# A change to a kernel

A Trainium2 kernel in raw Bass. Each change is traced through the code before it is run; then its result is given, and at the end why.

## The inputs

From the reference program:

~~~python
kernel_name = 'mk_adj_ffn_d1_adj_r2_d35f52'
~~~

The reference program's inputs, by name, type and shape:

~~~text
x: float32 [512, 128]
adj: int32 [512, 512]
L0_gnn_h_neigh: float32 [512, 128]
L0_gnn_Wq: float32 [128, 128]
L0_gnn_bq: float32 [128]
L0_gnn_Wk: float32 [128, 128]
L0_gnn_bk: float32 [128]
L0_gnn_Wv: float32 [128, 128]
L0_gnn_bv: float32 [128]
L0_gnn_Wo: float32 [128, 128]
L0_gnn_bo: float32 [128]
L0_gnn_E: float32 [2, 128]
L0_ffn_route_id: int32 [64]
L0_ffn_Wi: float32 [256, 128]
L0_ffn_bi: float32 [256]
L0_ffn_Wr: float32 [2, 16, 256, 256]
L0_ffn_br: float32 [2, 16, 256]
L0_ffn_Ws: float32 [2, 1, 256, 256]
L0_ffn_bs: float32 [2, 1, 256]
L0_ffn_Wo: float32 [128, 256]
L0_ffn_bo: float32 [128]
~~~

## The kernel

This version passes the check below. Parts that the changes do not touch are left out, as marked.

~~~python
from contextlib import ExitStack
import numpy as np
import concourse.bass as bass
from concourse import mybir
ALU = mybir.AluOpType
ACT = mybir.ActivationFunctionType
F32 = mybir.dt.float32
BF16 = mybir.dt.bfloat16
I32 = mybir.dt.int32
F32R = mybir.dt.float32r
P = 128
N = 512
D = 128
C = N // P
H = 8
DH = D // H
HS = 32
HG = P // HS
G = H // HG
HID = 256
KH = HID // P
L = 2
E = 16
GR = 64
RPG = N // GR
PAIRS = E + C - 1
LAST = PAIRS - C + 1
EPS = 1e-5
NEG = -1e30
FLOOR = -1e15
TINY = 1e-30
BLOCKS = ((0, 0), (0, 1), (1, 0), (1, 1))
MROW = len(BLOCKS) * DH
SROWS = 96
MP = H // 2
UNITS = 2 * C
STEPS = MP * C
SLOTS = 6
MAXBANKS = 3
EXPBANK = 3
OUTBANK = 7
WPARTS = 4
EARLY = {}
LATE = {}
def _columns(table, fields):
    at = 0
    for name, width in fields:
        table[name] = (at, at + width)
        at += width
    return at
EARLY_W = _columns(EARLY, [("ident", P), ("wk", D), ("bk", 1), ("hnT", N), ("ET", 2), ("wq", D), ("bq", 1)])
LATE_W = _columns(LATE, [("wv", G * P), ("bv", G * P), ("wo", D), ("bo", D), ("iota", N), ("tile_of", N), ("ones", P),
                         ("row_no", C), ("group_of", C), ("in_group", 1), ("cap", 1), ("wi", HID), ("bi", KH),
                         ("ws", L * KH * HID), ("fwo", KH * D), ("fbo", D)])
RING = []
for _n in range(MP * UNITS):
    RING.append(("unit", _n))
# ... lines 58 to 60 left out
BANK_OF = {entry: _i % MAXBANKS for _i, entry in enumerate(RING)}
PER_STEP = 2
TURNS_BEFORE = [0, 5, 9]
ACCBANK = [4, 0]
def gnn_ffn_kernel(nc, x, early, late, adj, adjT, route_tok, route_row, br, bs, wr, out):
    with ExitStack() as ctx:
        def sb(name, shape, dt=F32):
            return ctx.enter_context(nc.sbuf_tensor(name, shape, dt))
        def sem(name):
            return ctx.enter_context(nc.semaphore(name))
        xs = sb("xs", [P, C, D])
        ea = sb("ea", [P, EARLY_W])
        la = sb("la", [P, LATE_W])
        with nc.sbuf_tensor("adj_i", [P, C, N], I32) as adj_i, nc.sbuf_tensor("adjT_i", [P, C, N], I32) as adjT_i:
            pass
        gather = sb("gather", [P, C, N], F32R)
        scatter = sb("scatter", [P, C, N], F32R)
# ... lines 78 to 87 left out
        msgT = sb("msgT", [P, N])
        q_part = sb("q_part", [P, 2, N], F32R)
        k_part = sb("k_part", [P, 2, N], F32R)
# ... lines 91 to 98 left out
        onT = sb("onT", [P, N])
        x_bo = sb("x_bo", [P, C, D])
        x2 = sb("x2", [P, C, D])
# ... lines 102 to 112 left out
        first = sb("first", [P, 1])
        past = sb("past", [P, N])
        pair_r = sb("pair_r", [P, N])
        onehot = sb("onehot", [P, N])
        turn = sb("turn", [1, 3, PAIRS])
        table = sb("table", [1, 2, PAIRS], I32)
        slot_d = sb("slot_d", [P, C, P])
        slot_r = sb("slot_r", [P, N])
        wsi = sb("wsi", [P, L, KH, HID])
        br_s = sb("br_s", [E, L * HID])
        bs_s = sb("bs_s", [E, L * HID])
        bias = sb("bias", [P, L * HID])
        with nc.sbuf_tensor("q_stack", [P, H, N], F32R) as q_stack, nc.sbuf_tensor("k_stack", [P, H, N], F32R) as k_stack:
            pass
        w = [sb("w1", [P, E * KH * HID])]
        w.insert(0, sb("w0", [P, E * KH * HID]))
        hT = [sb(f"hT{l}", [P, KH, N]) for l in range(L + 1)]
        with nc.sbuf_tensor("pT", [P, SLOTS, 2, N], F32) as pT:
# ... lines 131 to 136 left out
        ps = ctx.enter_context(nc.psum_tensor("ps", [P, 8, N], F32))
        def e_(name):
            a, b = EARLY[name]
            return ea[:, a:b]
        def l_(name):
            a, b = LATE[name]
            return la[:, a:b]
        ident = e_("ident")
        ws = l_("ws").rearrange("p (l k h) -> p l k h", l=L, k=KH)
        fwo = l_("fwo").rearrange("p (k d) -> p k d", k=KH)
        wi = l_("wi")
        def table_value(engine, row, i, below):
            return nc.values_load(table[0:1, row, i:i + 1], engines=(engine,), min_val=0, max_val=below - 1,
                                  skip_runtime_bounds_check_because="counts of windows and experts bound it")
        x_in = sem("x_in")
        early_in = sem("early_in")
        adj_in = sem("adj_in")
        adjT_in = sem("adjT_in")
        late_in = sem("late_in")
        route_in = sem("route_in")
        bias_in = sem("bias_in")
        w_in = [sem(f"w{l}_in") for l in range(L)]
        out_done = sem("out_done")
        dve_step = sem("dve_step")
        pool_step = sem("pool_step")
        var_ready = sem("var_ready")
        rstd_ready = sem("rstd_ready")
# ... lines 164 to 168 left out
        v_psum = sem("v_psum")
        v_ready = sem("v_ready")
# ... lines 171 to 174 left out
        stack_rows = sem("stack_rows")
        k_stacked = sem("k_stacked")
        q_stacked = sem("q_stacked")
# ... lines 178 to 195 left out
        attn_psum = sem("attn_psum")
        x_bo_ready = sem("x_bo_ready")
        x2_ready = sem("x2_ready")
# ... lines 199 to 201 left out
        past_ready = sem("past_ready")
        pair_psum = sem("pair_psum")
        pair_ready = sem("pair_ready")
        table_ready = sem("table_ready")
        onehot_ready = sem("onehot_ready")
        gather_ready = sem("gather_ready")
        slot_d_ready = sem("slot_d_ready")
        slot_r_psum = sem("slot_r_psum")
        slot_r_ready = sem("slot_r_ready")
        scatter_ready = sem("scatter_ready")
        wsi_ready = sem("wsi_ready")
        bias_ready = sem("bias_ready")
        zT_psum = sem("zT_psum")
        zT_ready = sem("zT_ready")
# ... lines 216 to 222 left out
        hT_ready = sem("hT_ready")
# ... lines 224 to 233 left out
        def _(sp):
            sp.dma_start(xs[:], x.rearrange("(c p) d -> p c d", p=P)).then_inc(x_in, 16)
            sp.dma_start(ea[:], early).then_inc(early_in, 16)
            sp.dma_start(adj_i[:], adj.rearrange("(c p) n -> p c n", p=P)).then_inc(adj_in, 16)
            sp.dma_start(adjT_i[:], adjT.rearrange("(c p) n -> p c n", p=P)).then_inc(adjT_in, 16)
            def stack(dst, src, side, signal):
                for n, parts in enumerate(BLOCKS):
                    sp.dma_start(dst[n * DH:(n + 1) * DH, :, :].bitcast(F32),
                                 src[:, parts[side], :].bitcast(F32)).then_inc(signal, 16)
            part = E // WPARTS * KH * HID
            def load_weights(l, n):
                sp.dma_start(w[l][:, n * part:(n + 1) * part], wr[l, :, n * part:(n + 1) * part]).then_inc(w_in[l], 16)
            sp.wait_ge(k_high, 1)
            sp.wait_ge(k_low, 1)
            stack(k_stack, k_part, 1, k_stacked)
            sp.wait_ge(q_high, 1)
            sp.wait_ge(q_low, 1)
            stack(q_stack, q_part, 0, q_stacked)
            sp.dma_start(la[:], late).then_inc(late_in, 16)
            sp.dma_start(route_t[:], route_tok).then_inc(route_in, 16)
            sp.dma_start(route_r[:], route_row.to_broadcast([P, GR])).then_inc(route_in, 16)
# ... lines 255 to 273 left out
        def _(pool):
            steps = [0]
            def link(ins):
                steps[0] += 1
                ins.then_inc(pool_step, 1)
                pool.wait_ge(pool_step, steps[0])
            link(nc.gpsimd.memset(half[:], -0.5))
            nc.gpsimd.memset(q_stack[MROW:SROWS, :, :].bitcast(F32), 0.0).then_inc(stack_rows, 1)
            pool.wait_ge(stack_rows, 1)
            pool.wait_ge(var_ready, 1)
            nc.gpsimd.tensor_tensor(rstd[:], var_eps[:], half[:], ALU.pow).then_inc(rstd_ready, 1)
            pool.wait_ge(rstd_ready, 1)
            nc.gpsimd.memset(k_stack[MROW:SROWS, :, :].bitcast(F32), -1.0).then_inc(stack_rows, 1)
            pool.wait_ge(stack_rows, 2)
            pool.wait_ge(early_in, 16)
            nc.gpsimd.tensor_copy(ident_b[:], ident).then_inc(ident_b_ready, 1)
            pool.wait_ge(adjT_in, 16)
# ... lines 291 to 296 left out
                ins = nc.gpsimd.tensor_tensor(x_bo[:, c, :], xs[:, c, :], l_("bo"), ALU.add)
            ins.then_inc(x_bo_ready, 1)
            for l in range(L):
                for k in range(KH):
                    for m in range(KH):
                        cols = slice(m * P, (m + 1) * P)
                        if m == k:
                            ins = nc.gpsimd.tensor_tensor(wsi[:, l, k, cols], ws[:, l, k, cols], ident, ALU.add)
                        else:
                            ins = nc.gpsimd.tensor_copy(wsi[:, l, k, cols], ws[:, l, k, cols])
            ins.then_inc(wsi_ready, 1)
            pool.wait_ge(bias_in, 32)
            link(nc.gpsimd.memset(bias[:], 0.0))
            nc.gpsimd.tensor_tensor(bias[0:E, :], br_s[:], bs_s[:], ALU.add).then_inc(bias_ready, 1)
            pool.wait_ge(bias_ready, 1)
            pool.wait_ge(slot_ready, 1)
            for c in range(C):
                ins = nc.gpsimd.tensor_scalar(slot_d[:, c, :], ident, slot[:, c:c + 1], None, ALU.mult)
            ins.then_inc(slot_d_ready, 1)
            for c in range(C):
                ins = nc.gpsimd.tensor_scalar(gather[:, c, :], l_("iota"), slot[:, c:c + 1], None, ALU.is_equal)
            ins.then_inc(gather_ready, 1)
            pool.wait_ge(slot_r_ready, 1)
            for c in range(C):
                a = LATE["row_no"][0] + c
                ins = nc.gpsimd.tensor_scalar(scatter[:, c, :], slot_r[:], la[:, a:a + 1], None, ALU.is_equal)
            ins.then_inc(scatter_ready, 1)
            pool.wait_ge(var_ready, 2)
            nc.gpsimd.tensor_tensor(rstd[:], var_eps[:], half[:], ALU.pow).then_inc(rstd_ready, 1)
            pool.wait_ge(x2_ready, 1)
            for c in range(C):
                ins = nc.gpsimd.tensor_tensor(x2_bo[:, c, :], x2[:, c, :], l_("fbo"), ALU.add)
            ins.then_inc(x2_bo_ready, 1)
        @block.scalar
        def _(act):
            act.preload_act_table(ACT.Exp)
            act.wait_ge(early_in, 16)
# ... lines 334 to 339 left out
            def maxima_high(p):
                act.wait_ge(m_psum, p + 1)
                nc.scalar.activation(m_part[:, p, 0, :], ps[0:UNITS, BANK_OF["turn", p], 0:P], ACT.Identity)\
                    .then_inc(m_high, 1)
            maxima_high(0)
            for s in range(STEPS):
                if s in TURNS_BEFORE:
                    maxima_high(TURNS_BEFORE.index(s) + 1)
                act.wait_ge(exp_psum, s + 1)
# ... lines 349 to 382 left out
        def _(dve):
            steps = [0]
            def link(ins):
                steps[0] += 1
                ins.then_inc(dve_step, 1)
                dve.wait_ge(dve_step, steps[0])
            def statistics(src):
                for c in range(C):
                    ins = nc.vector.bn_stats(stats[:, c, :], src[:, c, :])
                link(ins)
                for c in range(C):
                    ins = nc.vector.bn_aggr(mv[:, c, :], stats[:, c, :])
                link(ins)
                nc.vector.tensor_scalar(var_eps[:], mv[:, :, 1], EPS, None, ALU.add).then_inc(var_ready, 1)
            def normed(src, dst, c):
                return nc.vector.tensor_scalar(dst[:, c, :], src[:, c, :], mv[:, c, 0:1], rstd[:, c:c + 1],
                                               ALU.subtract, ALU.mult)
            dve.wait_ge(x_in, 16)
            statistics(xs)
            dve.wait_ge(early_in, 16)
            a = EARLY["ET"][0] + 1
# ... lines 404 to 416 left out
            def pair_max(p):
                for c in range(C):
                    for j in range(2):
                        n = p * UNITS + c * 2 + j
                        dve.wait_ge(max_psum, n + 1)
                        if n >= 2:
                            dve.wait_ge(max_read, n - 1)
                        nc.vector.tensor_tensor_reduce(junk[:, n % 2, :], ps[:, BANK_OF["unit", n], :], mask[:, c, :],
                                                       1.0, FLOOR, ALU.add, ALU.max,
                                                       maxima[:, p, j, c:c + 1]).then_inc(max_read, 1)
                        if p > 0 and c == 1 and j == 0:
                            maxima_low(p - 1)
            def maxima_low(p):
                dve.wait_ge(m_high, p + 1)
                nc.vector.tensor_tensor(m_part[:, p, 1, :], ps[0:UNITS, BANK_OF["turn", p], 0:P],
                                        m_part[:, p, 0, :].bitcast(F32), ALU.subtract).then_inc(m_low, 1)
            def values():
                dve.wait_ge(late_in, 16)
                dve.wait_ge(v_psum, 1)
                for b in range(2):
                    ins = nc.vector.tensor_tensor(
                        v[:, 2 * b:2 * b + 2, :], ps[:, EXPBANK + b, :].rearrange("p (a m) -> p a m", a=2),
                        l_("bv").unsqueeze(1).to_broadcast([P, 2, G * P]), ALU.add)
                ins.then_inc(v_ready, 1)
            def routing():
                dve.wait_ge(route_in, 32)
                dve.wait_ge(late_in, 16)
                nc.vector.scalar_tensor_tensor(key_r[:], route_r[:], float(GR), l_("iota")[:, 0:GR],
                                               ALU.mult, ALU.add)
                link(nc.vector.scalar_tensor_tensor(key_t[:], route_t[:], float(GR), l_("group_of"),
                                                    ALU.mult, ALU.add))
                for c in range(C):
                    ins = nc.vector.tensor_scalar(less[:, c, :], key_r[:], key_t[:, c:c + 1], None,
                                                  ALU.is_lt, ALU.add, accum_out=slot_g[:, c:c + 1])
                link(ins)
                nc.vector.tensor_scalar(slot[:], slot_g[:], float(RPG), l_("in_group"),
                                        ALU.mult, ALU.add).then_inc(slot_ready, 1)
                link(nc.vector.tensor_scalar(less[:, C, :], route_r[:, :], l_("row_no")[:, 0:1], None,
                                             ALU.is_le, ALU.add, accum_out=count[:, :]))
                link(nc.vector.tensor_scalar(first[:, :], count[:, :], float(RPG), l_("cap")[:, :],
                                             ALU.mult, ALU.min))
                nc.vector.tensor_scalar(past[:, :], l_("iota")[:, :], first[:, :], None,
                                        ALU.is_ge).then_inc(past_ready, 1)
            def pair_table():
                dve.wait_ge(pair_ready, 1)
                nc.vector.scalar_tensor_tensor(onehot[:], pair_r[:], l_("row_no")[:, 0:1],
                                               l_("tile_of"), ALU.subtract, ALU.is_equal)\
                    .then_inc(onehot_ready, 1)
                numbers = l_("iota")[0:1, 0:PAIRS]
                link(nc.vector.tensor_scalar(turn[:, 0, :], numbers, pair_r[0:1, P:P + 1], None, ALU.is_ge))
                link(nc.vector.scalar_tensor_tensor(turn[:, 1, :], numbers, pair_r[0:1, 2 * P:2 * P + 1],
                                                    turn[:, 0, :], ALU.is_ge, ALU.add))
                link(nc.vector.scalar_tensor_tensor(turn[:, 2, :], numbers, pair_r[0:1, 3 * P:3 * P + 1],
                                                    turn[:, 1, :], ALU.is_ge, ALU.add))
                nc.vector.tensor_tensor(table[:, 0, :], numbers, turn[:, 2, :], ALU.subtract).then_inc(table_ready, 1)
                nc.vector.tensor_copy(table[:, 1, :], turn[:, 2, :]).then_inc(table_ready, 1)
            def normalize(g):
                dve.wait_ge(o_psum, g + 1)
                o = ps[:, OUTBANK, :].rearrange("p (c j m) -> p c j m", c=C, j=HG)
                link(nc.vector.tensor_scalar(den[:, g], o[:, :, :, DH], TINY, None, ALU.max))
                link(nc.vector.reciprocal(rden[:, g], den[:, g]))
                on_g = on[:].rearrange("p c (g j d) -> p g c j d", g=G, j=HG)[:, g]
                for c in range(C):
                    ins = nc.vector.tensor_tensor(on_g[:, c], o[:, c, :, 0:DH],
                                                  rden[:, g, c].unsqueeze(2).to_broadcast([P, HG, DH]), ALU.mult)
                ins.then_inc(on_ready, 1)
            pair_max(0)
            pair_max(1)
            values()
            routing()
            pair_max(2)
            pair_max(3)
            maxima_low(3)
            normalize(0)
            pair_table()
            normalize(1)
            dve.wait_ge(attn_psum, 1)
            dve.wait_ge(x_bo_ready, 1)
            nc.vector.tensor_tensor(x2[:].rearrange("p c d -> p (c d)"), ps[:, 1, :],
                                    x_bo[:].rearrange("p c d -> p (c d)"), ALU.add).then_inc(x2_ready, 1)
            dve.wait_ge(x2_ready, 1)
            statistics(x2)
            dve.wait_ge(rstd_ready, 2)
            for c in range(C):
# ... lines 501 to 506 left out
            nc.vector.tensor_scalar(hT[0][:, 1, :], ps[:, 0, :], l_("bi")[:, 1:2], 0.0,
                                    ALU.add, ALU.max).then_inc(h0_dve, 1)
# ... lines 509 to 512 left out
                nc.vector.tensor_copy(hT[l + 1][:, :, t * P:(t + 1) * P],
                                      ps[:, ACCBANK[l] + t, HID:2 * HID].rearrange("p (k s) -> p k s", k=KH))\
                    .then_inc(hT_ready, 1)
            dve.wait_ge(table_ready, 2)
            for l in range(L):
                for i in range(PAIRS):
                    n = l * PAIRS + i
                    if l > 0 and i < C:
                        turned(l - 1, i)
                        dve.wait_ge(hT_ready, (l - 1) * C + i + 1)
                    if n >= 3:
                        dve.wait_ge(pair_done, n - 2)
                    t = table_value(mybir.EngineType.DVE, 1, i, C)
                    nc.vector.scalar_tensor_tensor(picked[:, n % 3],
                                                   pair_r[:, bass.ds(t * P, P)].unsqueeze(1).to_broadcast([P, KH, P]),
                                                   float(i),
# ... lines 529 to 544 left out
        def _(pe):
            def mm(o, a, b, start=True, stop=True, pos=None):
                return nc.tensor.matmul(o, a, b, start=start, stop=stop, skip_group_check=True, tile_position=pos)
            pe.wait_ge(msgT_ready, 1)
            mm(ps[:, 1, :], e_("wk"), msgT[:]).then_inc(k_psum, 1)
            for c in range(C):
                pe.wait_ge(xn_ready, c + 1)
                ins = nc.tensor.transpose(ps[:, 0, c * P:(c + 1) * P], xn[:, c, :], ident)
            ins.then_inc(xnT_psum, 1)
            pe.wait_ge(xnT_ready, 1)
            mm(ps[:, 2, :], e_("wq"), xnT[:]).then_inc(q_psum, 1)
            def values():
                pe.wait_ge(late_in, 16)
                for a in range(C):
                    ins = mm(ps[:, EXPBANK + a // 2, (a % 2) * G * P:(a % 2 + 1) * G * P], msgT[:, a * P:(a + 1) * P],
                             l_("wv"))
                ins.then_inc(v_psum, 1)
            def fill(i):
                kind, n = RING[i]
# ... lines 564 to 599 left out
            def turn_outputs(g):
                pe.wait_ge(oT_ready, g + 1)
                for c in range(C):
                    ins = nc.tensor.transpose(ps[:, OUTBANK, c * P:(c + 1) * P], oT[:, c * P:(c + 1) * P], ident)
                ins.then_inc(o_psum, 1)
            pe.wait_ge(stack_rows, 2)
            pe.wait_ge(k_stacked, 16 * len(BLOCKS))
            pe.wait_ge(q_stacked, 16 * len(BLOCKS))
            pe.wait_ge(q_low, 1)
# ... lines 609 to 614 left out
            for s in range(STEPS + 1):
# ... lines 616 to 627 left out
                if s == 3 * C - 1:
                    pe.wait_ge(max_read, MP * UNITS)
                    pe.wait_ge(m_low, MP)
                    pe.wait_ge(past_ready, 1)
                    mm(ps[:, 1, :], l_("ones"), past[:]).then_inc(pair_psum, 1)
                    pe.wait_ge(slot_d_ready, 1)
                    for c in range(C):
                        ins = mm(ps[:, 2, c * P:(c + 1) * P], l_("ones"), slot_d[:, c, :])
                    ins.then_inc(slot_r_psum, 1)
            turn_outputs(1)
            pe.wait_ge(on_ready, G)
# ... lines 639 to 641 left out
            pe.wait_ge(onT_ready, 1)
            pe.wait_ge(pair_ready, 1)
            for c in range(C):
                ins = mm(ps[:, 1, c * P:(c + 1) * P], onT[:, c * P:(c + 1) * P], l_("wo"))
            ins.then_inc(attn_psum, 1)
            def acc(l, t):
                return ps[:, ACCBANK[l] + t, :]
            def add_bias(l):
                for t in range(C):
                    mm(acc(l, t)[:, 0:HID], onehot[:, t * P:(t + 1) * P], bias[:, l * HID:(l + 1) * HID], stop=False)
            def add_shared(l, t):
                for k in range(KH):
                    mm(acc(l, t)[:, 0:HID], hT[l][:, k, t * P:(t + 1) * P], wsi[:, l, k, :], start=False, stop=False)
            def turn_window(l, t):
                pe.wait_ge(h_ready, l * C + t + 1)
                for k in range(KH):
                    ins = nc.tensor.transpose(acc(l, t)[:, HID + k * P:HID + (k + 1) * P],
                                              hs[:, t, k * P:(k + 1) * P], ident)
                ins.then_inc(h_turned, 1)
            def add_pair(l, i):
                n = l * PAIRS + i
                e = table_value(mybir.EngineType.PE, 0, i, E)
                t = table_value(mybir.EngineType.PE, 1, i, C)
                pe.wait_ge(picked_ready, n + 1)
                flat = ps[:, ACCBANK[l]:ACCBANK[l] + C, :].rearrange("p b n -> p (b n)")
                for k in range(KH):
                    ins = mm(flat[:, bass.ds(t * N, HID)], picked[:, n % 3, k, :],
                             w[l][:, bass.ds(e * (KH * HID) + k * HID, HID)], start=False, stop=(k == KH - 1))
                ins.then_inc(pair_done, 1)
            pe.wait_ge(onehot_ready, 1)
            pe.wait_ge(bias_ready, 1)
            add_bias(0)
            pe.wait_ge(gather_ready, 1)
            pe.wait_ge(slot_r_ready, 1)
            for c in range(C):
# ... lines 677 to 681 left out
            pe.wait_ge(zT_ready, 1)
            mm(ps[:, 3, :], wi[:, 0:P], zT[:]).then_inc(h0_psum, 1)
            mm(ps[:, 0, :], wi[:, P:2 * P], zT[:]).then_inc(h0_psum, 1)
            pe.wait_ge(h0_act, 1)
            pe.wait_ge(h0_dve, 1)
            pe.wait_ge(wsi_ready, 1)
            pe.wait_ge(table_ready, 2)
            for t in range(C):
                add_shared(0, t)
            add_bias(1)
            def unsort(t):
                for n in range(2):
                    pe.wait_ge(h_low if n else h_ready, t + 1 if n else (L - 1) * C + t + 1)
                    for k in range(KH):
                        ins = mm(ps[:, 4 + k, :], hs_part[:, n, t, k * P:(k + 1) * P], scatter[:, t, :],
                                 start=(t == 0 and n == 0), stop=(t == C - 1 and n == 1))
                        if t == C - 1 and n == 1:
                            ins.then_inc(unsorted_psum, 1)
            for l in range(L):
                last = l == L - 1
                if last:
                    pe.wait_ge(scatter_ready, 1)
                pe.wait_ge(w_in[l], 16 * WPARTS)
                for i in range(PAIRS):
                    add_pair(l, i)
                    if i >= LAST and not last:
# ... lines 708 to 710 left out
                if last:
                    unsort(C - 1)
                    break
                pe.wait_ge(hT_ready, l * C + 1)
                add_shared(l + 1, 0)
                turn_window(l, C - 1)
                for t in range(1, C):
                    pe.wait_ge(hT_ready, l * C + t + 1)
                    add_shared(l + 1, t)
            pe.wait_ge(unsorted_act, 1)
            pe.wait_ge(unsorted_dve, 1)
            for c in range(C):
# ... lines 723 to 727 left out
def _pack(table, width, parts):
    packed = np.zeros((P, width), np.float32)
    for name, a in parts.items():
        lo, hi = table[name]
        packed[:, lo:hi] = a
    return packed
def _by_d(a):
    return a.reshape(H, DH, *a.shape[1:]).swapaxes(0, 1).reshape(a.shape)
def _head_columns(a):
    wide = np.zeros((a.shape[0], G * HG, HS), a.dtype)
    wide[:, :, :DH] = a.reshape(a.shape[0], G * HG, DH)
    return wide.reshape(a.shape[0], G * P)
def _head_bias(b):
    wide = np.zeros((G * HG, HS), b.dtype)
    wide[:, :DH] = b.reshape(G * HG, DH)
    wide[:, DH] = 1
    return wide.reshape(G * P)
def kernel(x, adj, L0_gnn_h_neigh, L0_gnn_Wq, L0_gnn_bq, L0_gnn_Wk, L0_gnn_bk, L0_gnn_Wv, L0_gnn_bv, L0_gnn_Wo,
# ... lines 746 to 749 left out
    to = np.asarray
    rows = np.arange(P, dtype=np.float32)[:, None]
    cols = np.arange(N, dtype=np.float32)[None, :]
    early = _pack(EARLY, EARLY_W, {
        "ident": np.eye(P, dtype=np.float32),
        "wq": _by_d(to(L0_gnn_Wq)).T, "bq": _by_d(to(L0_gnn_bq))[:, None],
        "hnT": to(L0_gnn_h_neigh).T, "ET": to(L0_gnn_E).T,
        "wk": _by_d(to(L0_gnn_Wk)).T, "bk": _by_d(to(L0_gnn_bk))[:, None],
    })
    late = _pack(LATE, LATE_W, {
        "wv": _head_columns(to(L0_gnn_Wv).T), "bv": _head_bias(to(L0_gnn_bv))[None, :],
        "wo": to(L0_gnn_Wo).T, "bo": to(L0_gnn_bo)[None, :],
        "iota": cols, "tile_of": cols // P, "ones": np.ones((P, P), np.float32),
        "row_no": rows + P * np.arange(C, dtype=np.float32), "in_group": rows % RPG,
        "group_of": rows // RPG + P // RPG * np.arange(C, dtype=np.float32),
        "cap": np.where(rows < E, 2.0 * N, (rows - E + 1) * P),
# ... lines 766 to 770 left out
    route = to(L0_ffn_route_id)
    adj = to(adj)
    arrays = {
        "x": to(x), "early": early, "late": late, "adj": adj, "adjT": adj.T,
        "route_tok": np.repeat(route, RPG).reshape(C, P).T, "route_row": route[None, :],
        "br": to(L0_ffn_br).transpose(1, 0, 2).reshape(E, L * HID),
        "bs": to(L0_ffn_bs).reshape(1, L * HID),
        "wr": to(L0_ffn_Wr).transpose(0, 3, 1, 2).reshape(L, KH, P, E, HID).transpose(0, 2, 3, 1, 4).reshape(L, P, -1),
    }
    nc = bacc.Bacc("TRN2", target_bir_lowering=False, num_devices=1)
    given, args = {}, []
    for name, a in arrays.items():
        given[f"in_{name}"] = np.ascontiguousarray(a)
        args.append(nc.dram_tensor(f"in_{name}", a.shape, mybir.dt.from_np(a.dtype), kind="ExternalInput").ap())
    out = nc.dram_tensor("out", (N, D), F32, kind="ExternalOutput").ap()
# ... lines 786 to 788 left out
~~~

## The check

Each version is built for the chip and then run in the instruction-level simulator with its race detector on. The run must end, and the outputs must be finite and agree with the reference within bounds. A version can fail by a data race, a semaphore race, a deadlock, NaN or inf, wrong values, a read of memory that it has not written, or a refusal by the build. The simulator fills memory that was never written with NaN and refuses most reads of bytes that still belong to an earlier tile. The race detector takes semaphore waits and drains, with what follows from them, as order. Queue order serves between TensorE's matmuls and transposes, except in the row-tile case below; on another engine it does not order a compute instruction's write after an earlier compute instruction's read, whatever the distance. It also counts as data races, when nothing orders them, two engines on one PSUM bank and 32-partition quadrant, reads included; two matmuls from different row tiles of one tiling mode into one bank and quadrant; and two Pool instructions in which different Q7 cores both read or both write the same 16 partitions, the cores being counted from each operand's start partition. A wait on an engine's compute instruction covers its earlier compute instructions. Most reads of SBUF or PSUM bytes last written under another tensor's name are refused, padding included.

## Change 1, to the kernel above

~~~diff
--- before.py
+++ after.py
@@ -29,7 +29,7 @@
 NEG = -1e30
 FLOOR = -1e15
 TINY = 1e-30
-BLOCKS = ((0, 0), (0, 1), (1, 0), (1, 1))
+BLOCKS = ((0, 0), (0, 1), (1, 0))
 MROW = len(BLOCKS) * DH
 SROWS = 96
 MP = H // 2
@@ -40,7 +40,10 @@
 EXPBANK = 3
 OUTBANK = 7
 WPARTS = 4
+WARM = 10
+KEEP_WARM = 16
 EARLY = {}
+MIDDLE = {}
 LATE = {}
 def _columns(table, fields):
     at = 0
@@ -49,9 +52,9 @@
         at += width
     return at
 EARLY_W = _columns(EARLY, [("ident", P), ("wk", D), ("bk", 1), ("hnT", N), ("ET", 2), ("wq", D), ("bq", 1)])
-LATE_W = _columns(LATE, [("wv", G * P), ("bv", G * P), ("wo", D), ("bo", D), ("iota", N), ("tile_of", N), ("ones", P),
-                         ("row_no", C), ("group_of", C), ("in_group", 1), ("cap", 1), ("wi", HID), ("bi", KH),
-                         ("ws", L * KH * HID), ("fwo", KH * D), ("fbo", D)])
+MIDDLE_W = _columns(MIDDLE, [("wv", G * P), ("bv", G * P), ("ones", P)])
+LATE_W = _columns(LATE, [("wo", D), ("bo", D), ("iota", N), ("tile_of", N), ("row_no", C), ("group_of", C), ("in_group", 1),
+                         ("cap", 1), ("wi", HID), ("bi", KH), ("ws", L * KH * HID), ("fwo", KH * D), ("fbo", D)])
 RING = []
 for _n in range(MP * UNITS):
     RING.append(("unit", _n))
@@ -62,7 +65,7 @@
 PER_STEP = 2
 TURNS_BEFORE = [0, 5, 9]
 ACCBANK = [4, 0]
-def gnn_ffn_kernel(nc, x, early, late, adj, adjT, route_tok, route_row, br, bs, wr, out):
+def gnn_ffn_kernel(nc, x, early, middle, late, adj, adjT, route_tok, route_row, br, bs, wr, out):
     with ExitStack() as ctx:
         def sb(name, shape, dt=F32):
             return ctx.enter_context(nc.sbuf_tensor(name, shape, dt))
@@ -70,7 +73,9 @@
             return ctx.enter_context(nc.semaphore(name))
         xs = sb("xs", [P, C, D])
         ea = sb("ea", [P, EARLY_W])
+        ma = sb("ma", [P, MIDDLE_W])
         la = sb("la", [P, LATE_W])
+        warm = sb("warm", [P, N], BF16)
         with nc.sbuf_tensor("adj_i", [P, C, N], I32) as adj_i, nc.sbuf_tensor("adjT_i", [P, C, N], I32) as adjT_i:
             pass
         gather = sb("gather", [P, C, N], F32R)
@@ -113,15 +118,15 @@
         first = sb("first", [P, 1])
         past = sb("past", [P, N])
         pair_r = sb("pair_r", [P, N])
-        onehot = sb("onehot", [P, N])
-        turn = sb("turn", [1, 3, PAIRS])
-        table = sb("table", [1, 2, PAIRS], I32)
+        onehot = sb("onehot", [P, N], F32R)
+        turn = sb("turn", [1, 2, PAIRS])
+        window = sb("window", [1, PAIRS], I32)
         slot_d = sb("slot_d", [P, C, P])
         slot_r = sb("slot_r", [P, N])
-        wsi = sb("wsi", [P, L, KH, HID])
         br_s = sb("br_s", [E, L * HID])
         bs_s = sb("bs_s", [E, L * HID])
-        bias = sb("bias", [P, L * HID])
+        bias = sb("bias", [E, L * HID])
+        bias_part = sb("bias_part", [P, 2, L * HID], F32R)
         with nc.sbuf_tensor("q_stack", [P, H, N], F32R) as q_stack, nc.sbuf_tensor("k_stack", [P, H, N], F32R) as k_stack:
             pass
         w = [sb("w1", [P, E * KH * HID])]
@@ -138,6 +143,9 @@
         def e_(name):
             a, b = EARLY[name]
             return ea[:, a:b]
+        def m_(name):
+            a, b = MIDDLE[name]
+            return ma[:, a:b]
         def l_(name):
             a, b = LATE[name]
             return la[:, a:b]
@@ -145,17 +153,20 @@
         ws = l_("ws").rearrange("p (l k h) -> p l k h", l=L, k=KH)
         fwo = l_("fwo").rearrange("p (k d) -> p k d", k=KH)
         wi = l_("wi")
-        def table_value(engine, row, i, below):
-            return nc.values_load(table[0:1, row, i:i + 1], engines=(engine,), min_val=0, max_val=below - 1,
-                                  skip_runtime_bounds_check_because="counts of windows and experts bound it")
+        def window_of(engine, i):
+            return nc.values_load(window[0:1, i:i + 1], engines=(engine,), min_val=max(0, i - E + 1),
+                                  max_val=min(i, C - 1),
+                                  skip_runtime_bounds_check_because="a pair's number is its expert plus its window")
         x_in = sem("x_in")
         early_in = sem("early_in")
         adj_in = sem("adj_in")
         adjT_in = sem("adjT_in")
+        middle_in = sem("middle_in")
+        warm_ready = sem("warm_ready")
         late_in = sem("late_in")
         route_in = sem("route_in")
         bias_in = sem("bias_in")
-        w_in = [sem(f"w{l}_in") for l in range(L)]
+        w_in = [[sem(f"w{l}_{n}_in") for n in range(WPARTS)] for l in range(L)]
         out_done = sem("out_done")
         dve_step = sem("dve_step")
         pool_step = sem("pool_step")
@@ -202,14 +213,14 @@
         past_ready = sem("past_ready")
         pair_psum = sem("pair_psum")
         pair_ready = sem("pair_ready")
-        table_ready = sem("table_ready")
+        window_ready = sem("window_ready")
         onehot_ready = sem("onehot_ready")
         gather_ready = sem("gather_ready")
         slot_d_ready = sem("slot_d_ready")
         slot_r_psum = sem("slot_r_psum")
         slot_r_ready = sem("slot_r_ready")
         scatter_ready = sem("scatter_ready")
-        wsi_ready = sem("wsi_ready")
+        w_ready = [sem(f"w{l}_ready") for l in range(L)]
         bias_ready = sem("bias_ready")
         zT_psum = sem("zT_psum")
         zT_ready = sem("zT_ready")
@@ -235,20 +246,27 @@
             sp.dma_start(xs[:], x.rearrange("(c p) d -> p c d", p=P)).then_inc(x_in, 16)
             sp.dma_start(ea[:], early).then_inc(early_in, 16)
             sp.dma_start(adj_i[:], adj.rearrange("(c p) n -> p c n", p=P)).then_inc(adj_in, 16)
-            sp.dma_start(adjT_i[:], adjT.rearrange("(c p) n -> p c n", p=P)).then_inc(adjT_in, 16)
-            def stack(dst, src, side, signal):
+            def stack(dst, src, side, part, signal):
                 for n, parts in enumerate(BLOCKS):
-                    sp.dma_start(dst[n * DH:(n + 1) * DH, :, :].bitcast(F32),
-                                 src[:, parts[side], :].bitcast(F32)).then_inc(signal, 16)
+                    if parts[side] == part:
+                        sp.dma_start(dst[n * DH:(n + 1) * DH, :, :].bitcast(F32),
+                                     src[:, part, :].bitcast(F32)).then_inc(signal, 16)
             part = E // WPARTS * KH * HID
             def load_weights(l, n):
-                sp.dma_start(w[l][:, n * part:(n + 1) * part], wr[l, :, n * part:(n + 1) * part]).then_inc(w_in[l], 16)
+                cols = slice((WPARTS - 1 - n) * part, (WPARTS - n) * part)
+                sp.dma_start(w[l][:, cols], wr[l, :, cols]).then_inc(w_in[l][n], 16)
+            sp.wait_ge(stack_rows, 1)
             sp.wait_ge(k_high, 1)
+            stack(k_stack, k_part, 1, 0, k_stacked)
             sp.wait_ge(k_low, 1)
-            stack(k_stack, k_part, 1, k_stacked)
+            stack(k_stack, k_part, 1, 1, k_stacked)
+            sp.wait_ge(stack_rows, 2)
             sp.wait_ge(q_high, 1)
+            stack(q_stack, q_part, 0, 0, q_stacked)
             sp.wait_ge(q_low, 1)
-            stack(q_stack, q_part, 0, q_stacked)
+            stack(q_stack, q_part, 0, 1, q_stacked)
+            sp.dma_start(adjT_i[:], adjT.rearrange("(c p) n -> p c n", p=P)).then_inc(adjT_in, 16)
+            sp.dma_start(ma[:], middle).then_inc(middle_in, 16)
             sp.dma_start(la[:], late).then_inc(late_in, 16)
             sp.dma_start(route_t[:], route_tok).then_inc(route_in, 16)
             sp.dma_start(route_r[:], route_row.to_broadcast([P, GR])).then_inc(route_in, 16)
@@ -278,13 +296,10 @@
                 ins.then_inc(pool_step, 1)
                 pool.wait_ge(pool_step, steps[0])
             link(nc.gpsimd.memset(half[:], -0.5))
-            nc.gpsimd.memset(q_stack[MROW:SROWS, :, :].bitcast(F32), 0.0).then_inc(stack_rows, 1)
-            pool.wait_ge(stack_rows, 1)
+            nc.gpsimd.memset(k_stack[0:SROWS, :, :].bitcast(F32), -1.0).then_inc(stack_rows, 1)
             pool.wait_ge(var_ready, 1)
             nc.gpsimd.tensor_tensor(rstd[:], var_eps[:], half[:], ALU.pow).then_inc(rstd_ready, 1)
-            pool.wait_ge(rstd_ready, 1)
-            nc.gpsimd.memset(k_stack[MROW:SROWS, :, :].bitcast(F32), -1.0).then_inc(stack_rows, 1)
-            pool.wait_ge(stack_rows, 2)
+            nc.gpsimd.memset(q_stack[0:SROWS, :, :].bitcast(F32), 0.0).then_inc(stack_rows, 1)
             pool.wait_ge(early_in, 16)
             nc.gpsimd.tensor_copy(ident_b[:], ident).then_inc(ident_b_ready, 1)
             pool.wait_ge(adjT_in, 16)
@@ -298,17 +313,15 @@
             ins.then_inc(x_bo_ready, 1)
             for l in range(L):
                 for k in range(KH):
-                    for m in range(KH):
-                        cols = slice(m * P, (m + 1) * P)
-                        if m == k:
-                            ins = nc.gpsimd.tensor_tensor(wsi[:, l, k, cols], ws[:, l, k, cols], ident, ALU.add)
-                        else:
-                            ins = nc.gpsimd.tensor_copy(wsi[:, l, k, cols], ws[:, l, k, cols])
-            ins.then_inc(wsi_ready, 1)
-            pool.wait_ge(bias_in, 32)
-            link(nc.gpsimd.memset(bias[:], 0.0))
-            nc.gpsimd.tensor_tensor(bias[0:E, :], br_s[:], bs_s[:], ALU.add).then_inc(bias_ready, 1)
-            pool.wait_ge(bias_ready, 1)
+                    cols = slice(k * P, (k + 1) * P)
+                    link(nc.gpsimd.tensor_tensor(ws[:, l, k, cols], ws[:, l, k, cols], ident, ALU.add))
+            def add_shared(l):
+                part = E // WPARTS
+                for n in range(WPARTS):
+                    pool.wait_ge(w_in[l][n], 16)
+                    at = w[l][:].rearrange("p (n e c) -> p n e c", n=WPARTS, e=part)[:, WPARTS - 1 - n]
+                    shared = ws[:, l].rearrange("p k h -> p (k h)").unsqueeze(1).to_broadcast([P, part, KH * HID])
+                    nc.gpsimd.tensor_tensor(at, at, shared, ALU.add).then_inc(w_ready[l], 1)
             pool.wait_ge(slot_ready, 1)
             for c in range(C):
                 ins = nc.gpsimd.tensor_scalar(slot_d[:, c, :], ident, slot[:, c:c + 1], None, ALU.mult)
@@ -316,6 +329,7 @@
             for c in range(C):
                 ins = nc.gpsimd.tensor_scalar(gather[:, c, :], l_("iota"), slot[:, c:c + 1], None, ALU.is_equal)
             ins.then_inc(gather_ready, 1)
+            add_shared(0)
             pool.wait_ge(slot_r_ready, 1)
             for c in range(C):
                 a = LATE["row_no"][0] + c
@@ -323,10 +337,11 @@
             ins.then_inc(scatter_ready, 1)
             pool.wait_ge(var_ready, 2)
             nc.gpsimd.tensor_tensor(rstd[:], var_eps[:], half[:], ALU.pow).then_inc(rstd_ready, 1)
-            pool.wait_ge(x2_ready, 1)
+            pool.wait_ge(x2_ready, C)
             for c in range(C):
                 ins = nc.gpsimd.tensor_tensor(x2_bo[:, c, :], x2[:, c, :], l_("fbo"), ALU.add)
             ins.then_inc(x2_bo_ready, 1)
+            add_shared(1)
         @block.scalar
         def _(act):
             act.preload_act_table(ACT.Exp)
@@ -342,6 +357,10 @@
                 nc.scalar.activation(m_part[:, p, 0, :], ps[0:UNITS, BANK_OF["turn", p], 0:P], ACT.Identity)\
                     .then_inc(m_high, 1)
             maxima_high(0)
+            act.wait_ge(v_psum, 1)
+            for b in range(2):
+                ins = nc.scalar.activation(v[:, 2 * b:2 * b + 2, :], ps[:, EXPBANK + b, :], ACT.Identity)
+            ins.then_inc(v_ready, 1)
             for s in range(STEPS):
                 if s in TURNS_BEFORE:
                     maxima_high(TURNS_BEFORE.index(s) + 1)
@@ -397,6 +416,7 @@
             def normed(src, dst, c):
                 return nc.vector.tensor_scalar(dst[:, c, :], src[:, c, :], mv[:, c, 0:1], rstd[:, c:c + 1],
                                                ALU.subtract, ALU.mult)
+            nc.vector.memset(warm[:], 0.0).then_inc(warm_ready, 1)
             dve.wait_ge(x_in, 16)
             statistics(xs)
             dve.wait_ge(early_in, 16)
@@ -418,26 +438,18 @@
                 for c in range(C):
                     for j in range(2):
                         n = p * UNITS + c * 2 + j
+                        if p > 0 and c == 1 and j == 0:
+                            maxima_low(p - 1)
                         dve.wait_ge(max_psum, n + 1)
                         if n >= 2:
                             dve.wait_ge(max_read, n - 1)
                         nc.vector.tensor_tensor_reduce(junk[:, n % 2, :], ps[:, BANK_OF["unit", n], :], mask[:, c, :],
                                                        1.0, FLOOR, ALU.add, ALU.max,
                                                        maxima[:, p, j, c:c + 1]).then_inc(max_read, 1)
-                        if p > 0 and c == 1 and j == 0:
-                            maxima_low(p - 1)
             def maxima_low(p):
                 dve.wait_ge(m_high, p + 1)
                 nc.vector.tensor_tensor(m_part[:, p, 1, :], ps[0:UNITS, BANK_OF["turn", p], 0:P],
                                         m_part[:, p, 0, :].bitcast(F32), ALU.subtract).then_inc(m_low, 1)
-            def values():
-                dve.wait_ge(late_in, 16)
-                dve.wait_ge(v_psum, 1)
-                for b in range(2):
-                    ins = nc.vector.tensor_tensor(
-                        v[:, 2 * b:2 * b + 2, :], ps[:, EXPBANK + b, :].rearrange("p (a m) -> p a m", a=2),
-                        l_("bv").unsqueeze(1).to_broadcast([P, 2, G * P]), ALU.add)
-                ins.then_inc(v_ready, 1)
             def routing():
                 dve.wait_ge(route_in, 32)
                 dve.wait_ge(late_in, 16)
@@ -466,10 +478,15 @@
                 link(nc.vector.tensor_scalar(turn[:, 0, :], numbers, pair_r[0:1, P:P + 1], None, ALU.is_ge))
                 link(nc.vector.scalar_tensor_tensor(turn[:, 1, :], numbers, pair_r[0:1, 2 * P:2 * P + 1],
                                                     turn[:, 0, :], ALU.is_ge, ALU.add))
-                link(nc.vector.scalar_tensor_tensor(turn[:, 2, :], numbers, pair_r[0:1, 3 * P:3 * P + 1],
-                                                    turn[:, 1, :], ALU.is_ge, ALU.add))
-                nc.vector.tensor_tensor(table[:, 0, :], numbers, turn[:, 2, :], ALU.subtract).then_inc(table_ready, 1)
-                nc.vector.tensor_copy(table[:, 1, :], turn[:, 2, :]).then_inc(table_ready, 1)
+                nc.vector.scalar_tensor_tensor(window[:, :], numbers, pair_r[0:1, 3 * P:3 * P + 1],
+                                               turn[:, 1, :], ALU.is_ge, ALU.add).then_inc(window_ready, 1)
+            def biases():
+                dve.wait_ge(bias_in, 32)
+                link(nc.vector.tensor_tensor(bias[:], br_s[:], bs_s[:], ALU.add))
+                link(nc.vector.memset(bias_part[:].bitcast(F32), 0.0))
+                link(nc.vector.tensor_copy(bias_part[0:E, 0, :], bias[:]))
+                nc.vector.tensor_tensor(bias_part[0:E, 1, :], bias[:], bias_part[0:E, 0, :].bitcast(F32),
+                                        ALU.subtract).then_inc(bias_ready, 1)
             def normalize(g):
                 dve.wait_ge(o_psum, g + 1)
                 o = ps[:, OUTBANK, :].rearrange("p (c j m) -> p c j m", c=C, j=HG)
@@ -482,19 +499,20 @@
                 ins.then_inc(on_ready, 1)
             pair_max(0)
             pair_max(1)
-            values()
             routing()
             pair_max(2)
             pair_max(3)
             maxima_low(3)
             normalize(0)
+            biases()
             pair_table()
             normalize(1)
-            dve.wait_ge(attn_psum, 1)
             dve.wait_ge(x_bo_ready, 1)
-            nc.vector.tensor_tensor(x2[:].rearrange("p c d -> p (c d)"), ps[:, 1, :],
-                                    x_bo[:].rearrange("p c d -> p (c d)"), ALU.add).then_inc(x2_ready, 1)
-            dve.wait_ge(x2_ready, 1)
+            for c in range(C):
+                dve.wait_ge(attn_psum, c + 1)
+                nc.vector.tensor_tensor(x2[:, c, :], ps[:, 1, c * P:(c + 1) * P], x_bo[:, c, :],
+                                        ALU.add).then_inc(x2_ready, 1)
+            dve.wait_ge(x2_ready, C)
             statistics(x2)
             dve.wait_ge(rstd_ready, 2)
             for c in range(C):
@@ -513,7 +531,7 @@
                 nc.vector.tensor_copy(hT[l + 1][:, :, t * P:(t + 1) * P],
                                       ps[:, ACCBANK[l] + t, HID:2 * HID].rearrange("p (k s) -> p k s", k=KH))\
                     .then_inc(hT_ready, 1)
-            dve.wait_ge(table_ready, 2)
+            dve.wait_ge(window_ready, 1)
             for l in range(L):
                 for i in range(PAIRS):
                     n = l * PAIRS + i
@@ -522,7 +540,7 @@
                         dve.wait_ge(hT_ready, (l - 1) * C + i + 1)
                     if n >= 3:
                         dve.wait_ge(pair_done, n - 2)
-                    t = table_value(mybir.EngineType.DVE, 1, i, C)
+                    t = window_of(mybir.EngineType.DVE, i)
                     nc.vector.scalar_tensor_tensor(picked[:, n % 3],
                                                    pair_r[:, bass.ds(t * P, P)].unsqueeze(1).to_broadcast([P, KH, P]),
                                                    float(i),
@@ -545,6 +563,11 @@
         def _(pe):
             def mm(o, a, b, start=True, stop=True, pos=None):
                 return nc.tensor.matmul(o, a, b, start=start, stop=stop, skip_group_check=True, tile_position=pos)
+            def hold_clock(times):
+                for _ in range(times):
+                    mm(ps[:, OUTBANK, :], warm[:, 0:P], warm[:])
+            pe.wait_ge(warm_ready, 1)
+            hold_clock(WARM)
             pe.wait_ge(msgT_ready, 1)
             mm(ps[:, 1, :], e_("wk"), msgT[:]).then_inc(k_psum, 1)
             for c in range(C):
@@ -554,10 +577,11 @@
             pe.wait_ge(xnT_ready, 1)
             mm(ps[:, 2, :], e_("wq"), xnT[:]).then_inc(q_psum, 1)
             def values():
-                pe.wait_ge(late_in, 16)
+                pe.wait_ge(middle_in, 16)
                 for a in range(C):
-                    ins = mm(ps[:, EXPBANK + a // 2, (a % 2) * G * P:(a % 2 + 1) * G * P], msgT[:, a * P:(a + 1) * P],
-                             l_("wv"))
+                    at = ps[:, EXPBANK + a // 2, (a % 2) * G * P:(a % 2 + 1) * G * P]
+                    mm(at, m_("ones")[0:1, :], m_("bv")[0:1, :], stop=False)
+                    ins = mm(at, msgT[:, a * P:(a + 1) * P], m_("wv"), start=False)
                 ins.then_inc(v_psum, 1)
             def fill(i):
                 kind, n = RING[i]
@@ -602,7 +626,7 @@
                 for c in range(C):
                     ins = nc.tensor.transpose(ps[:, OUTBANK, c * P:(c + 1) * P], oT[:, c * P:(c + 1) * P], ident)
                 ins.then_inc(o_psum, 1)
-            pe.wait_ge(stack_rows, 2)
+            hold_clock(KEEP_WARM)
             pe.wait_ge(k_stacked, 16 * len(BLOCKS))
             pe.wait_ge(q_stacked, 16 * len(BLOCKS))
             pe.wait_ge(q_low, 1)
@@ -629,10 +653,10 @@
                     pe.wait_ge(max_read, MP * UNITS)
                     pe.wait_ge(m_low, MP)
                     pe.wait_ge(past_ready, 1)
-                    mm(ps[:, 1, :], l_("ones"), past[:]).then_inc(pair_psum, 1)
+                    mm(ps[:, 1, :], m_("ones"), past[:]).then_inc(pair_psum, 1)
                     pe.wait_ge(slot_d_ready, 1)
                     for c in range(C):
-                        ins = mm(ps[:, 2, c * P:(c + 1) * P], l_("ones"), slot_d[:, c, :])
+                        ins = mm(ps[:, 2, c * P:(c + 1) * P], m_("ones"), slot_d[:, c, :])
                     ins.then_inc(slot_r_psum, 1)
             turn_outputs(1)
             pe.wait_ge(on_ready, G)
@@ -642,16 +666,13 @@
             pe.wait_ge(onT_ready, 1)
             pe.wait_ge(pair_ready, 1)
             for c in range(C):
-                ins = mm(ps[:, 1, c * P:(c + 1) * P], onT[:, c * P:(c + 1) * P], l_("wo"))
-            ins.then_inc(attn_psum, 1)
+                mm(ps[:, 1, c * P:(c + 1) * P], onT[:, c * P:(c + 1) * P], l_("wo")).then_inc(attn_psum, 1)
             def acc(l, t):
                 return ps[:, ACCBANK[l] + t, :]
-            def add_bias(l):
-                for t in range(C):
-                    mm(acc(l, t)[:, 0:HID], onehot[:, t * P:(t + 1) * P], bias[:, l * HID:(l + 1) * HID], stop=False)
-            def add_shared(l, t):
-                for k in range(KH):
-                    mm(acc(l, t)[:, 0:HID], hT[l][:, k, t * P:(t + 1) * P], wsi[:, l, k, :], start=False, stop=False)
+            def add_bias(l, t):
+                for n in range(2):
+                    mm(acc(l, t)[:, 0:HID], onehot[:, t * P:(t + 1) * P], bias_part[:, n, l * HID:(l + 1) * HID],
+                       start=(n == 0), stop=False)
             def turn_window(l, t):
                 pe.wait_ge(h_ready, l * C + t + 1)
                 for k in range(KH):
@@ -660,17 +681,20 @@
                 ins.then_inc(h_turned, 1)
             def add_pair(l, i):
                 n = l * PAIRS + i
-                e = table_value(mybir.EngineType.PE, 0, i, E)
-                t = table_value(mybir.EngineType.PE, 1, i, C)
+                t = window_of(mybir.EngineType.PE, i)
+                if i < E and i % (E // WPARTS) == 0:
+                    pe.wait_ge(w_ready[l], i // (E // WPARTS) + 1)
                 pe.wait_ge(picked_ready, n + 1)
                 flat = ps[:, ACCBANK[l]:ACCBANK[l] + C, :].rearrange("p b n -> p (b n)")
                 for k in range(KH):
+                    at = ((E - 1 - i) * KH + k) * HID
                     ins = mm(flat[:, bass.ds(t * N, HID)], picked[:, n % 3, k, :],
-                             w[l][:, bass.ds(e * (KH * HID) + k * HID, HID)], start=False, stop=(k == KH - 1))
+                             w[l][:, bass.ds(t * (KH * HID) + at, HID)], start=False, stop=(k == KH - 1))
                 ins.then_inc(pair_done, 1)
             pe.wait_ge(onehot_ready, 1)
             pe.wait_ge(bias_ready, 1)
-            add_bias(0)
+            for t in range(C):
+                add_bias(0, t)
             pe.wait_ge(gather_ready, 1)
             pe.wait_ge(slot_r_ready, 1)
             for c in range(C):
@@ -682,13 +706,14 @@
             pe.wait_ge(zT_ready, 1)
             mm(ps[:, 3, :], wi[:, 0:P], zT[:]).then_inc(h0_psum, 1)
             mm(ps[:, 0, :], wi[:, P:2 * P], zT[:]).then_inc(h0_psum, 1)
+            pe.wait_ge(window_ready, 1)
+            pe.wait_ge(x2_ready, C)
+            add_bias(1, 1)
+            add_bias(1, 2)
             pe.wait_ge(h0_act, 1)
+            add_bias(1, 3)
             pe.wait_ge(h0_dve, 1)
-            pe.wait_ge(wsi_ready, 1)
-            pe.wait_ge(table_ready, 2)
-            for t in range(C):
-                add_shared(0, t)
-            add_bias(1)
+            add_bias(1, 0)
             def unsort(t):
                 for n in range(2):
                     pe.wait_ge(h_low if n else h_ready, t + 1 if n else (L - 1) * C + t + 1)
@@ -701,7 +726,6 @@
                 last = l == L - 1
                 if last:
                     pe.wait_ge(scatter_ready, 1)
-                pe.wait_ge(w_in[l], 16 * WPARTS)
                 for i in range(PAIRS):
                     add_pair(l, i)
                     if i >= LAST and not last:
@@ -711,12 +735,7 @@
                 if last:
                     unsort(C - 1)
                     break
-                pe.wait_ge(hT_ready, l * C + 1)
-                add_shared(l + 1, 0)
                 turn_window(l, C - 1)
-                for t in range(1, C):
-                    pe.wait_ge(hT_ready, l * C + t + 1)
-                    add_shared(l + 1, t)
             pe.wait_ge(unsorted_act, 1)
             pe.wait_ge(unsorted_dve, 1)
             for c in range(C):
@@ -756,10 +775,13 @@
         "hnT": to(L0_gnn_h_neigh).T, "ET": to(L0_gnn_E).T,
         "wk": _by_d(to(L0_gnn_Wk)).T, "bk": _by_d(to(L0_gnn_bk))[:, None],
     })
+    middle = _pack(MIDDLE, MIDDLE_W, {
+        "wv": _head_columns(to(L0_gnn_Wv).T), "bv": _head_bias(to(L0_gnn_bv))[None, :],
+        "ones": np.ones((P, P), np.float32),
+    })
     late = _pack(LATE, LATE_W, {
-        "wv": _head_columns(to(L0_gnn_Wv).T), "bv": _head_bias(to(L0_gnn_bv))[None, :],
         "wo": to(L0_gnn_Wo).T, "bo": to(L0_gnn_bo)[None, :],
-        "iota": cols, "tile_of": cols // P, "ones": np.ones((P, P), np.float32),
+        "iota": cols, "tile_of": cols // P,
         "row_no": rows + P * np.arange(C, dtype=np.float32), "in_group": rows % RPG,
         "group_of": rows // RPG + P // RPG * np.arange(C, dtype=np.float32),
         "cap": np.where(rows < E, 2.0 * N, (rows - E + 1) * P),
@@ -771,11 +793,11 @@
     route = to(L0_ffn_route_id)
     adj = to(adj)
     arrays = {
-        "x": to(x), "early": early, "late": late, "adj": adj, "adjT": adj.T,
+        "x": to(x), "early": early, "middle": middle, "late": late, "adj": adj, "adjT": adj.T,
         "route_tok": np.repeat(route, RPG).reshape(C, P).T, "route_row": route[None, :],
         "br": to(L0_ffn_br).transpose(1, 0, 2).reshape(E, L * HID),
         "bs": to(L0_ffn_bs).reshape(1, L * HID),
-        "wr": to(L0_ffn_Wr).transpose(0, 3, 1, 2).reshape(L, KH, P, E, HID).transpose(0, 2, 3, 1, 4).reshape(L, P, -1),
+        "wr": to(L0_ffn_Wr)[:, ::-1].transpose(0, 3, 1, 2).reshape(L, KH, P, E, HID).transpose(0, 2, 3, 1, 4).reshape(L, P, -1),
     }
     nc = bacc.Bacc("TRN2", target_bir_lowering=False, num_devices=1)
     given, args = {}, []
~~~

### Trace

1. The diff, in order.
- `BLOCKS` goes from 4 to 3 entries: `MROW` 64→48, `k_stacked`/`q_stacked` total 48.
- `wv`, `bv`, `ones` move to `ma` (`middle_in`); new `warm`.
- `onehot` becomes F32R; `table`→`window`; `wsi` goes; `bias` is [16,512]; new `bias_part`.
- `window_of` with bounds per i; `w_in[l][n]`, `w_ready[l]`, `window_ready`.
- SP: stacking split by part behind `stack_rows`; `adjT` later; weight parts reversed.
- Pool: memsets over rows 0:96; `ws` updated in place; `add_shared` into `w[l]`; `x2_ready` count C.
- ACT: copies banks 3, 4 into `v`.
- DVE: `warm` memset, `maxima_low` earlier, `values` removed, `window`, `biases`, `x2` per chunk from bank 1.
- PE: `hold_clock` on bank 7, bias row in `values`, `attn_psum` per matmul, `add_bias(l, t)`, new `add_pair` index, `hT_ready` waits removed.
- Host: `middle`, experts reversed.

2. Stacks. Are the fill and the DMAs over the same rows ordered? Pool memsets `k_stack[0:96]` (`stack_rows`=1), then `q_stack[0:96]` (=2). SP has `wait_ge(stack_rows, 1)` before the k DMAs and `wait_ge(stack_rows, 2)` before the q DMAs. Side 1, part 0 gives n=0,2; part 1 gives n=1: rows 0:48, 3×16=48. Side 0 gives n=0,1, then n=2: also 48, equal to `16 * len(BLOCKS)`. Both increments come from Pool, and the check lets a wait on a later compute instruction cover earlier compute instructions. Both memsets start at partition 0, so no two Q7 cores share partitions. The removed `pe.wait_ge(stack_rows, 2)` is replaced by the chain memset → SP wait → DMA → `q_stacked`. The uses of `MROW`=48 are left out.

3. Can the new SP waits close a cycle? The q memset needs `var_ready` 1, which needs only `x_in`. Pool's `wait_ge(adjT_in, 16)` comes after both memsets. The producers of `k_high`, `q_high` and the readers of `adjT_i` are left out; the printed lines form no cycle. The removed `pool.wait_ge(rstd_ready, 1)` stood before the second `rstd` write, which still waits `var_ready` 2, raised by DVE far downstream of its use of `rstd`.

4. `hold_clock`. `warm` is written whole by the DVE memset, and PE has `wait_ge(warm_ready, 1)` first. The output is [128,512] fp32, one bank, from bf16 operands. The first printed read of bank 7 is `normalize`, behind `o_psum`, raised by later PE transposes; queue order on TensorE serves.

5. `values`. For a=0..3 `at` is bank 3 columns 0:256, 256:512, then bank 4 likewise. Each pair is a K=1 matmul with start, then a K=128 accumulate. The Trainium skill, "PSUM — Partial Sum Buffer", states that the first flag clears bits over the bank but leaves data. At a=1 the group of a=0 is already complete, so its sums stay. All K=1 matmuls start at partition 0, one row tile. `ma` is covered by `middle_in`, which also precedes the later `m_("ones")` reads on PE. ACT reads both banks after `v_psum`: 512 elements in, 2×256 out. The call site of `values` and the PE wait on `v_ready` are left out.

6. `maxima_low(p-1)` now precedes unit 8p+2 (10, 18, 26) instead of following it. It reads the turn bank after `m_high`, so it does not overlap ACT's read. Whether the turn entry needs unit 8p+2 read first depends on `RING` and `fill`, which are left out.

7. Weights. `load_weights(l, n)` fills part 3−n, 2048 columns. The host puts expert e at position 15−e, so n=0 holds experts 0..3. `add_shared` waits `w_in[l][n]` and adds `ws[:, l]`, finished by `link`. In `add_pair` the offset is (t+15−i)·512+k·256, position 15−(i−t). For i=0, t=0: 7680. For i=9, t in 0..3: positions 6..9. For i=18, t is bounded to 3: offset 0. All lie inside 8192. Expert i−t is at most i, and PE waits `w_ready` 1, 2, 3, 4 at i=0, 4, 8, 12, so each part is ready before use.

8. `biases`. `bias_in` 32 precedes the add; the memset covers all 128 partitions of `bias_part`, and each step before the subtract is linked. Both inputs of the subtract start at partition 0. PE waits `bias_ready` and `onehot_ready`; both matmul operands are F32R. `window` is read by DVE and PE after `window_ready` 1.

9. The attention output. PE now runs `mm(ps[:, 1, c * P:(c + 1) * P], ...).then_inc(attn_psum, 1)` for c=0..3 with no wait inside the loop. DVE runs `dve.wait_ge(attn_psum, c + 1)`, then reads `ps[:, 1, c * P:(c + 1) * P]`.
- c=0: the read of columns 0:128 is ordered after matmul 0 only. Matmuls 1, 2, 3 write columns 128:512 of bank 1 on all four quadrants.
- c=1, c=2: ordered after matmuls 1 and 2; matmul 3 is still free.
- c=3: ordered after all four.
Does anything put matmul 1 before or after the read at c=0? `wait_ge(x_bo_ready, 1)` comes from Pool and carries nothing about these matmuls. PE's `wait_ge(x2_ready, C)` stands after `zT_ready`, long after the loop. The old `attn_psum` increment on the last matmul was the line that ordered them. The same skill page warns that disjoint columns of one bank and quadrant still collide, and the check counts two engines on one bank and quadrant as a race. The pair is unordered on every schedule: a PSUM bank conflict on bank 1.

10. Later banks. `add_bias(1, 1)` writes bank 1 after `x2_ready` 4. Bank 2 follows `zT_ready`, bank 3 follows `h0_act`, bank 0 follows `h0_dve`. With the `hT_ready` waits gone, `unsort` writes banks 4, 5, which `turned(0, t)` reads. DVE waits `hT_ready` before picking pairs 19..22, and PE waits `picked_ready` before each pair, so from pair 22 on those reads are done. The lines that call `unsort` in the loop are left out. Pool's `x2_ready` count of 4 matches the four increments.

11. Space. `warm` adds 1 KiB, `bias_part` 4 KiB, `wsi` returns 4 KiB, and `ma` takes columns out of `la`; growth is small. `w1` (32 KiB) still takes exactly the bytes of the two 16 KiB stacks.

12. Weighing. Step 9 gives a fault that holds on every schedule and rests on printed lines alone. Earlier in the run lie only open points in left-out lines, among them `MROW`=48, the ring order under the moved `maxima_low`, and ACT's new `v_psum` wait. A build refusal of the differently shaped `v` copy is possible, but no printed line shows it. The version should build, run through attention, and be stopped by the race between DVE's read of bank 1 and PE's remaining `wo` matmuls.

Verdict before the run: it fails with a data race (chance of passing: 4 in 100).

### Result

The version failed with a data race.

~~~text
PsumBankConflict: PSUM bank conflict (core 0): DVE READ(ps) and the earlier PE WRITE(ps) both use PSUM bank 1, partitions 0-31, and nothing orders them: the earlier instruction is PE instruction #193 and engine DVE is only synchronized with PE instructions through #190.
Prior Instruction I-1263 :  PE Matmult out=[dt.float32@ps_set+896:[[4096, 128], [1, 128]]] in=[dt.float32@la_set:[[2956, 128], [1, 128]], dt.float32@onT_set+384:[[512, 128], [1, 128]]] start_tensor_calc=True stop_tensor_calc=True tile_size=(128, 128) tile_position=(0, 0)  update:S[attn_psum]++1
Current Instruction I-456 : DVE TensorTensor wait:S[attn_psum]>=1 out=[dt.float32@x2_set:[[512, 128], [1, 128]]] in=[dt.float32@ps_set+512:[[4096, 128], [1, 128]], dt.float32@x_bo_set:[[512, 128], [1, 128]]] op=AluOpType.add  update:S[x2_ready]++1
~~~

## Trying a fix

Step 9 found it: DVE's c=0 read at `ps_set+512`, bank 1, waits `attn_psum` ≥ 1, so PE counts only through #190, while #193 is the c=3 matmul at `ps_set+896`. All four matmuls must precede any read: the wait needs `C`, before the loop.

~~~diff
--- before.py
+++ after.py
@@ -509,6 +509,6 @@
             normalize(1)
             dve.wait_ge(x_bo_ready, 1)
-            for c in range(C):
-                dve.wait_ge(attn_psum, c + 1)
+            dve.wait_ge(attn_psum, C)
+            for c in range(C):
                 nc.vector.tensor_tensor(x2[:, c, :], ps[:, 1, c * P:(c + 1) * P], x_bo[:, c, :],
                                         ALU.add).then_inc(x2_ready, 1)
~~~

PE raises `attn_psum` four times, so the wait for `C` is reachable and puts all `wo` matmuls before the first read. The four adds still raise `x2_ready` to `C`, as Pool, PE and DVE expect, and no space changes. PE's next printed writes to bank 1 wait for `x2_ready`. What remains is everything after attention, not yet run: in-place weights, reversed experts, and left-out lines around `unsort`. Chance of passing: 80 in 100.

The patched version passed the check.

The pass bears out the cause and the forecast in the simulator; the patched version was not run on a chip. Hoisting the wait cures the fault and keeps the four adds; it gives up the overlap of early adds with later matmuls.

"All four matmuls must precede any read" is too strong: PE waiting for each read would also order them. That the in-place weights were "not yet run" is false for `ws`: those adds precede `slot_d_ready`, awaited before attention ended.

## Why change 1 failed

The check and the Trainium skill, "PSUM — Partial Sum Buffer", decide it: two engines on one bank and quadrant need an order, even on disjoint columns. Before the change, one increment after the loop protected these lines; that page has matmuls complete in program order.

A chip would be harmed where the accesses overlap in time: that page reports `PSUM_COLLISION`, status 1004, and mostly wrong read data (not run for this kernel).

The trace in hindsight. Step 9 decided it; its c=0 case, with matmul 3 as the write, is the reported pair. At c=1 matmul 2 is free as well as matmul 3, which the step leaves out.

Steps 2, 3, 5, 6 and 10 rested partly on left-out lines: the uses of `MROW`, the producers of `k_high` and `q_high`, the call of `values`, `RING` and `fill`, and the `unsort` calls. Step 12's possible refusal of the `v` copy was a guess; the version built. The trace named no second fault, and the run of the patched version showed none. The patched version keeps `MROW`=48, the moved `maxima_low`, ACT's `v_psum` wait and the removed `hT_ready` waits, so those doubts are settled for the simulator only.

To carry over. When a change splits one PSUM evacuation into column chunks with a semaphore count per matmul, check whether the chunks share a bank and quadrant. If they do, and the matmuls do not wait for the reads, the first read must wait for the last of those matmuls into that bank and quadrant, since disjoint columns do not separate the engines.
